# A change to a kernel

A Trainium2 kernel in raw Bass. Each change is traced through the code before it is run; then its result is given, and at the end why.

## The inputs

From the reference program:

~~~python
kernel_name = 'mk_cond_resid_d4_seqx_r4_8ca259'
~~~

The reference program's inputs, by name, type and shape:

~~~text
x: float32 [64, 64, 512]
itok_B_0_3: int32 [64]
itok_B_0_6: int32 [64]
itok_B_0_7: int32 [64]
itok_B_1_198: int32 [64]
L0_cond_W_base: float32 [512, 512]
L0_cond_Wt: float32 [512, 512]
L0_cond_A: float32 [4, 16, 512]
L0_cond_B_w: float32 [4, 512, 16]
L0_cond_Wp: float32 [512, 512]
L0_cond_scaling: float32 [4]
L1_cond_W: float32 [512, 512]
L1_cond_A: float32 [8, 16, 512]
L1_cond_Bm: float32 [8, 512, 16]
L1_cond_scalings: float32 [8]
L2_cond_weights: float32 [8, 64, 64]
L3_cond_weights: float32 [200, 64, 64]
~~~

## The kernel

This version passes the check below. Parts that the changes do not touch are left out, as marked.

~~~python
from contextlib import ExitStack
import concourse.bass as bass
from concourse import mybir
ALU = mybir.AluOpType
ACT = mybir.ActivationFunctionType
F32 = mybir.dt.float32
F32R = mybir.dt.float32r
I32 = mybir.dt.int32
PART = 128
BATCH = 64
SEQ = 64
D = 512
RANK = 16
# ... lines 14 to 17 left out
KC = D // PART
PAIRS = BATCH * SEQ // PART
QUAD = 4
QUADS = PAIRS // QUAD
W3_FIRST = 12
W3_TURN = 4
# ... lines 24 to 26 left out
ZR = 4 * RANK
W2J = E2 * SEQ // PART
def wait(eng, sem, value):
    if not isinstance(value, int) or value > 0:
        eng.wait_ge(sem, value)
def build(nc, x, e0_ids, e1_ids, e2_ids, e3_ids, w_base, w_t, a0, b0, w_p, s0, w1, a1, b1, s1, w2, w3, out):
    ctx = ExitStack()
    with ctx:
        def sb(name, shape, dt=F32, of=ctx):
            return of.enter_context(nc.sbuf_tensor(name, shape, dt))
        def sem(name):
            return ctx.enter_context(nc.semaphore(name))
        v_table = nc.dram_tensor("v_table", [EF * RANK + R1, D], F32, kind="Internal").ap()
        ident = sb("ident", [PART, PART])
        ident2 = sb("ident2", [PART, SEQ])
        blank = sb("blank", [PART, PART])
        owner = sb("owner", [PART, E1])
        ids = sb("ids", [PART, 4, BATCH], I32)
        ids_row = sb("ids_row", [1, 4, BATCH], I32)
        ids_f = sb("ids_f", [1, 4, BATCH], F32R)
        ones_row = sb("ones_row", [1, PART], F32R)
        one = sb("one", [1, PART])
        code_part = sb("code_part", [1, 3, BATCH], I32)
        ef_code = sb("ef_code", [1, PAIRS], I32)
        ef_code2 = sb("ef_code2", [1, PAIRS // 2], I32)
        g_code = sb("g_code", [1, QUADS], I32)
        lane = sb("lane", [PART, PAIRS], I32)
        lane64 = sb("lane64", [PART, PAIRS], I32)
        w3_rows = sb("w3_rows", [PART, PAIRS], I32)
# ... lines 56 to 58 left out
        ef_ids = sb("ef_ids", [PART, 3, BATCH])
        v_rows = sb("v_rows", [PART, 2, QUADS], I32)
        first = ExitStack()
        w1_sb = sb("w1_sb", [PART, KC, KC, PART], of=first)
        wp_sb = sb("wp_sb", [PART, KC, D], of=first)
        first.close()
        g01 = sb("g01", [PART, 2, KC, D], F32R)
        second = ExitStack()
# ... lines 67 to 76 stand in the diff
        yy = [sb(f"yy{u}", [PART, KC, 2, PART], F32R) for u in range(QUAD)]
        wb = sb("wb", [PART, 2, KC, D], F32R)
        g1 = sb("g1", [PART, 2, KC, D], F32R)
        a0_sb = sb("a0_sb", [R0, D])
        a1_sb = sb("a1_sb", [PART, D])
        b0_sb = sb("b0_sb", [PART, E0, KC, RANK])
        b1_sb = sb("b1_sb", [PART, E1, KC, RANK])
        s0_sb = sb("s0_sb", [PART, E0])
        s1_sb = sb("s1_sb", [PART, E1])
        w2_sb = sb("w2_sb", [PART, W2J, SEQ])
        b0_now = sb("b0_now", [PART, KC, E0, RANK])
        b1_by = sb("b1_by", [PART, KC, E1, RANK])
        a0T = sb("a0T", [PART, KC, R0])
        a1T = sb("a1T", [PART, 2, KC, R1], F32R)
        vu = sb("vu", [PART, D])
        v0T = sb("v0T", [PART, KC, 2, R0], F32R)
        gu1T = sb("gu1T", [PART, D])
        v1 = sb("v1", [PART, D])
        cross_sum = sb("cross_sum", [PART, R0])
        cross = sb("cross", [PART, 2, R0])
        v0g1_low = sb("v0g1_low", [R0, D])
        v0g1 = sb("v0g1", [PART, D])
        v_tab = sb("v_tab", [PART, E1 // 2, D])
        u_tab = sb("u_tab", [PART, KC, E0 + E1, RANK])
# ... lines 101 to 118 stand in the diff
        ident2_set = sem("ident2_set")
        ids_in, ids_f_set = sem("ids_in"), sem("ids_f_set")
        ids_spread, ids_set = sem("ids_spread"), sem("ids_set")
        a1_in = sem("a1_in")
        w1_in = [sem(f"w1_in{k}") for k in range(KC)]
        wb_in = [sem(f"wb_in{k}") for k in range(KC)]
        a0_in, wt_in = sem("a0_in"), sem("wt_in")
        wp_in = [sem(f"wp_in{h}") for h in range(2)]
        b0_in, b1_in, w2_in = sem("b0_in"), sem("b1_in"), sem("w2_in")
        w3_in = [sem(f"w3_in{n}") for n in range(3)]
        w3_more = sem("w3_more")
        w1_plus, wb_plus = sem("w1_plus"), sem("wb_plus")
        b_scaled = sem("b_scaled")
        w3_plus = sem("w3_plus")
        setup_ps = sem("setup_ps")
        setup_act = sem("setup_act")
        setup_dve = sem("setup_dve")
        table_out = sem("table_out")
        iota_set, code_step, code_set, rows_set = sem("iota_set"), sem("code_step"), sem("code_set"), sem("rows_set")
        v_rows_set = sem("v_rows_set")
        w2_placed = sem("w2_placed")
        p_done, p_set = sem("p_done"), sem("p_set")
        x_in = [sem(f"x_in{h}") for h in range(2)]
        y_done, yh_set, yl_set = sem("y_done"), sem("yh_set"), sem("yl_set")
        yf_set = sem("yf_set")
        u_placed = sem("u_placed")
        z_done, z_set = sem("z_done"), sem("z_set")
        v_in = sem("v_in")
        v_done = sem("v_done")
        o_done, o_set, o_set_dve = sem("o_done"), sem("o_set"), sem("o_set_dve")
        o_out = [sem(f"o_out{h}") for h in range(2)]
        x_rows = x.rearrange("(n b) s d -> n (b s) d", b=2).rearrange("n p d -> p n d")
        out_rows = out.rearrange("(n b) s d -> n (b s) d", b=2).rearrange("n p d -> p n d")
# ... lines 152 to 158 stand in the diff
                     "g01_0", "g01_1", "g01_2", "g01_3"]
# ... lines 160 to 172 stand in the diff
        def bank_of(name):
            return bank[ORDER[name]]
        block = ctx.enter_context(nc.Block())
        @block.sync
        def _(sp):
# ... lines 178 to 180 left out
            def load_wb(k):
                sp.dma_start(wb_sb[:, k, :], wb_rows[:, k, :]).then_inc(wb_in[k], 16)
            for k in range(KC):
                sp.dma_start(w1_sb[:, k, :, :], w1_rows[:, k, :, :]).then_inc(w1_in[k], 16)
                if k < 2:
                    load_wb(k)
            for h in range(2):
                sp.dma_start(wp_sb[:, 2 * h:2 * h + 2, :], wp_rows[:, 2 * h:2 * h + 2, :]).then_inc(wp_in[h], 16)
            load_wb(2)
            sp.dma_start(a1_sb[:, :], a1.rearrange("f r d -> (f r) d")).then_inc(a1_in, 16)
            sp.dma_start(a0_sb[:, :], a0.rearrange("e r d -> (e r) d")).then_inc(a0_in, 16)
            sp.dma_start(w2_sb[:, :, :], w2.rearrange("e (a j) d -> (e a) j d", j=W2J)).then_inc(w2_in, 16)
            sp.dma_start(s0_sb[:, :], s0.partition_broadcast(PART)).then_inc(b0_in, 16)
            sp.dma_start(b0_sb[:, :, :, :], b0.rearrange("e (p s) r -> p e s r", s=KC)).then_inc(b0_in, 16)
            sp.dma_start(wt_sb[:, :, :], w_t.rearrange("(c p) d -> p c d", p=PART)).then_inc(wt_in, 16)
# ... lines 196 to 207 stand in the diff
                sp.dma_start(out_rows[:, PAIRS - QUAD + u, :], o_sb[:, u, :]).then_inc(o_out[u // 2], 16)
            def store(i, h):
                sp.wait_ge(o_set, 2 * i + h + 1)
# ... lines 211 to 234 stand in the diff
                sp.wait_ge(o_out[h], 16 * (QUADS - 1) + 32)
        @block.gpsimd
        def _(pool):
            nc.gpsimd.memset(ident[:, :], 0.0).then_inc(ones_set, 1)
            nc.gpsimd.iota(lane[:, :], pattern=[[0, PAIRS]], base=0, channel_multiplier=1).then_inc(iota_set, 1)
# ... lines 240 to 243 left out
            nc.gpsimd.affine_select(out=owner[:, :], in_=owner[:, :], compare_op=ALU.is_ge, fill=0.0,
                                    base=0, pattern=[[-RANK, E1]], channel_multiplier=1).then_inc(ones_set, 1)
            pool.wait_ge(ones_set, 3)
            nc.gpsimd.affine_select(out=owner[:, :], in_=owner[:, :], compare_op=ALU.is_ge, fill=0.0,
                                    base=RANK - 1, pattern=[[RANK, E1]], channel_multiplier=-1).then_inc(ident_set, 1)
            def gather_w3(pairs):
                for j in pairs:
                    pool.indirect_dma_start(
                        out=w3_all[:, j, :], out_offset=None, in_=w3_flat,
                        in_offset=bass.IndirectOffsetOnAxis(ap=w3_rows[:, j:j + 1], axis=0)
                    ).then_inc(w3_in[min(j // QUAD, 2)] if j < W3_FIRST else w3_more, 16)
            def fetch_v(i):
                wait(pool, v_done, 2 * QUAD * i)
                for h in range(2):
                    pool.indirect_dma_start(
                        out=v_sel[:, h, :], out_offset=None, in_=v_table,
                        in_offset=bass.IndirectOffsetOnAxis(ap=v_rows[:, h, i:i + 1], axis=0)
                    ).then_inc(v_in, 16)
            def place_u(i, h):
                code = pool.value_load(ef_code2[0:1, bass.ds(QUAD // 2 * i + h, 1)], min_val=0, max_val=(E0 * E1) ** 4 - 1)
                for u in range(2):
                    for b in range(2):
# ... lines 266 to 272 stand in the diff
                pool.wait_ge(wb_in[k], 16)
                blk = wb_sb[:, k, PART * k:PART * k + PART]
                nc.gpsimd.tensor_tensor(blk, blk, ident[:, :], ALU.add).then_inc(wb_plus, 1)
# ... lines 276 to 282 left out
            gather_w3(range(0, 1))
            plus_wb(2)
            gather_w3(range(1, 5))
            plus_wb(3)
# ... lines 287 to 312 stand in the diff
                act.dma_start(ids_row[:, n, :], t.partition_broadcast(1)).then_inc(ids_in, 16)
            def read(name, dst, src):
                act.wait_ge(setup_ps, place[name] + 1)
                nc.scalar.activation(dst, src, ACT.Copy).then_inc(setup_act, 1)
            def high(dst, src):
                nc.scalar.activation(dst, src, ACT.Copy).then_inc(setup_act, 1)
# ... lines 319 to 333 left out
            read("vu", vu[:, :], bank_of("vu"))
# ... lines 335 to 338 left out
                 bank_of("v1").rearrange("p (s n) -> p s n", s=KC))
            act.wait_ge(setup_dve, DVE_DONE["vuT"])
            read("vuT", u_tab[:, :, 0:E0, :].rearrange("p k e r -> p k (e r)"), vuT[:, :, 1, :])
# ... lines 342 to 397 stand in the diff
        @block.vector
        def _(dve):
            def link(ins):
# ... lines 401 to 404 left out
            def find_w3_rows():
                dve.wait_ge(iota_set, 1)
                for b in range(2):
                    half = slice(SEQ * b, SEQ * b + SEQ)
                    link(nc.vector.tensor_scalar(lane64[half, :], lane[half, :], float(-SEQ * b), None, ALU.add))
                    last = nc.vector.scalar_tensor_tensor(
                        out=w3_rows[half, :], in0=ids[half, 3, :].rearrange("p (j b) -> p b j", b=2)[:, b],
                        scalar=float(SEQ), in1=lane64[half, :], op0=ALU.mult, op1=ALU.add)
# ... lines 413 to 415 left out
            def find_row_shift():
# ... lines 417 to 420 left out
                for g in range(4):
                    rows = slice(2 * RANK * g, 2 * RANK * g + 2 * RANK)
                    link(nc.vector.scalar_tensor_tensor(
                        out=row_shift[rows, :], in0=is_e[rows, :], scalar=float(RANK - EF * RANK), in1=lane[rows, 0:1],
# ... lines 425 to 427 left out
            def find_v_rows():
                dve.wait_ge(ids_set, 1)
# ... lines 430 to 434 left out
                for g in range(4):
                    rows = slice(2 * RANK * g, 2 * RANK * g + 2 * RANK)
                    step = 5 - 2 * (g % 2)
                    pick = ef_ids[rows, 2, :].rearrange("p (i c) -> p c i", i=QUADS)[:, g:g + step + 1:step]
                    nc.vector.scalar_tensor_tensor(
                        out=v_rows[rows, :, :], in0=pick, scalar=float(RANK),
                        in1=row_shift[rows, :].unsqueeze(2).to_broadcast([2 * RANK, 2, QUADS]),
                        op0=ALU.mult, op1=ALU.add).then_inc(v_rows_set, 1)
# ... lines 443 to 447 left out
            def read(name, dst, src, in1, op):
                dve.wait_ge(setup_ps, place[name] + 1)
                nc.vector.tensor_tensor(dst, src, in1, op).then_inc(setup_dve, 1)
            def low(dst, src, high, ready):
                dve.wait_ge(setup_act, ACT_DONE[ready])
                nc.vector.tensor_tensor(dst, src, high.bitcast(F32), ALU.subtract).then_inc(setup_dve, 1)
# ... lines 454 to 456 left out
            def low_wb(k):
                if k == 0:
                    dve.wait_ge(setup_dve, DVE_DONE["wb_high_0"])
                    nc.vector.tensor_tensor(wb[:, 1, 0, :], wb_sb[:, 0, :], wb[:, 0, 0, :].bitcast(F32),
                                            ALU.subtract).then_inc(setup_dve, 1)
# ... lines 462 to 467 left out
            nc.vector.tensor_copy(ones_row[:, :], one[:, :]).then_inc(ids_f_set, 1)
            dve.wait_ge(ident_set, 2)
            for b in range(2):
                half = slice(SEQ * b, SEQ * b + SEQ)
# ... lines 472 to 474 left out
            nc.vector.tensor_copy(wb[:, 0, 0, :], wb_sb[:, 0, :]).then_inc(setup_dve, 1)
            low_wb(0)
            low_g1(0)
            dve.wait_ge(ids_in, 64)
            nc.vector.tensor_copy(ids_f[:, :, :], ids_row[:, :, :]).then_inc(ids_f_set, 1)
# ... lines 480 to 486 stand in the diff
            link(nc.vector.scalar_tensor_tensor(out=code_part[:, 0, :], in0=ids_row[:, 1, :], scalar=float(E0),
                                                in1=ids_row[:, 0, :], op0=ALU.mult, op1=ALU.add))
            ef = code_part[:, 0, :].rearrange("p (j b) -> p b j", b=2)
# ... lines 490 to 495 left out
            for to in (code_part[:, 1, 0:BATCH // 2], code_part[:, 2, 0:BATCH // 4], g_code[:, :]):
                two = src.rearrange("p (j b) -> p b j", b=2)
                last = nc.vector.scalar_tensor_tensor(out=to, in0=two[:, 1], scalar=step_of, in1=two[:, 0],
                                                      op0=ALU.mult, op1=ALU.add)
                src, step_of = to, step_of * step_of
                if to.shape[1] > QUADS:
# ... lines 502 to 504 left out
            def copy(name, dst, src):
                dve.wait_ge(setup_ps, place[name] + 1)
                nc.vector.tensor_copy(dst, src).then_inc(setup_dve, 1)
# ... lines 508 to 514 left out
            w2_bank = bank_of("w2T")[0:SEQ, :].rearrange("p (j g a) -> p g a j", j=W2J, g=E2)
            eye = ident[0:SEQ, 0:SEQ].rearrange("p (a j) -> p a j", j=W2J).unsqueeze(1).to_broadcast([SEQ, E2, SEQ // W2J, W2J])
            for b in range(2):
# ... lines 518 to 532 stand in the diff
                    dve.wait_ge(w3_in[i], 16 * QUAD if i < 2 else 16 * (W3_FIRST - 2 * QUAD))
                else:
                    dve.wait_ge(w3_more, 16 * W3_TURN * (i - 2))
                if to is w3_now:
                    wait(dve, p_done, 2 * QUAD * i)
                nc.vector.tensor_tensor(to[:, :, :], w3_all[:, bass.ds(QUAD * i, QUAD), :], ident2[:, :].unsqueeze(1).to_broadcast([PART, QUAD, SEQ]),
                                        ALU.add).then_inc(w3_plus, 1)
            def load_g(i):
                return dve.value_load(g_code[0:1, bass.ds(i, 1)], min_val=0, max_val=E2 ** (2 * QUAD) - 1)
            def place_w2(i, to=w2_sel):
                if to is w2_sel:
                    wait(dve, p_done, 2 * QUAD * i)
                code = load_g(i)
                for u in range(QUAD):
                    for b in range(2):
                        g = (code >> (3 * (2 * u + b))) & (E2 - 1)
                        rows = slice(SEQ * b, SEQ * b + SEQ)
# ... lines 550 to 575 stand in the diff
            place_w2(1, w2_next)
            dve.wait_ge(setup_act, ACT_DONE["v0T"])
            vuT = bank_of("vuT").rearrange("p (k m r) -> p k m r", k=KC, m=2)
# ... lines 579 to 581 left out
            add_w3(0)
            copy("cross", cross_sum[:, :], bank_of("cross")[:, R0:2 * R0])
            dve.wait_ge(setup_dve, DVE_DONE["cross_lows"])
            read("cross", cross_sum[:, :], bank_of("cross")[:, 0:R0], cross_sum[:, :], ALU.add)
            dve.wait_ge(setup_dve, DVE_DONE["cross"])
            nc.vector.tensor_tensor(cross[:, 0, :], cross_sum[:, :], is_e[:, :].to_broadcast([PART, R0]),
                                    ALU.mult).then_inc(setup_dve, 1)
            dve.wait_ge(setup_dve, DVE_DONE["cross_even"])
            nc.vector.tensor_tensor(cross[:, 1, :], cross_sum[:, :], cross[:, 0, :],
                                    ALU.subtract).then_inc(setup_dve, 1)
            add_w3(1, w3_next)
# ... lines 593 to 610 stand in the diff
            turn(QUADS - 1, ahead=False, more=False)
            copy_out(QUADS - 1, 1)
        @block.tensor
        def _(pe):
            def free_bank(name):
                last = None
                for before in list(ORDER)[:place[name]]:
# ... lines 618 to 621 left out
                if last in DVE_DONE:
                    pe.wait_ge(setup_dve, DVE_DONE[last])
            def mm(dst, lhsT, rhs, start, stop):
                return nc.tensor.matmul(dst, lhsT, rhs, start=start, stop=stop)
            def gu1T_part(chunks):
                for k in chunks:
                    for a, b in ((0, 0), (0, 1), (1, 0)):
                        last = mm(bank_of("gu1T"), a1T[:, a, k, :], wb[:, b, k, :],
                                  k == 0 and a == b == 0, k == KC - 1 and a == 1)
                return last
            def flip(name, src, chunks, rows=PART):
                for k in range(chunks):
                    last = nc.tensor.transpose(bank_of(name)[:, rows * k:rows * k + rows],
                                               src[:, PART * k:PART * k + PART], ident[0:rows, 0:rows])
                last.then_inc(setup_ps, 1)
# ... lines 637 to 641 left out
            def g01_high():
                pe.wait_ge(setup_act, ACT_DONE["g1_0"])
                pe.wait_ge(setup_dve, DVE_DONE["wb_high_0"])
                for t in range(KC):
                    g01_part(0, t, ((0, 0),))
            def g01_step(k, blocks=range(KC)):
                pe.wait_ge(setup_dve, max(DVE_DONE[f"g1_{k}"], DVE_DONE[f"wb_low_{k}"]))
                for t in blocks:
                    last = g01_part(k, t, ((0, 1), (1, 0)) if k == 0 else ((0, 0), (0, 1), (1, 0)))
                    if k == KC - 1:
                        last.then_inc(setup_ps, 1)
            def keep_warm(count):
                for _ in range(count):
                    mm(o_ps[3][:, 0:SEQ], blank[:, :], blank[:, 0:SEQ], True, True)
# ... lines 656 to 658 left out
            def flip_w1(k):
# ... lines 660 to 663 left out
                last.then_inc(setup_ps, 1)
            flip_w1(0)
            keep_warm(6)
            g01_high()
# ... lines 668 to 674 stand in the diff
            pe.wait_ge(ids_set, 1)
            flip_w1(3)
            for s in range(KC):
# ... lines 678 to 683 left out
                last.then_inc(setup_ps, 1)
# ... lines 685 to 692 left out
            for n in range(W2J):
                last = nc.tensor.transpose(bank_of("w2T")[0:SEQ, PART * n:PART * n + PART],
                                           w2_sb[:, n, :], ident[:, :])
            last.then_inc(setup_ps, 1)
            g01_step(2)
            free_bank("vu")
            pe.wait_ge(b_scaled, 1)
            pe.wait_ge(setup_dve, DVE_DONE["a0T"])
            pe.wait_ge(setup_act, ACT_DONE["wpT_2"])
            pe.wait_ge(wt_in, 16)
            for s in range(KC):
                mm(bank_of("vu")[0:R0, :], b0_now[:, s, :, :].rearrange("p e r -> p (e r)"), wpT[:, s, :],
                   s == 0, s == KC - 1)
                last = mm(bank_of("vu")[R0:, :], a0T[:, s, :], wt_sb[:, s, :], s == 0, s == KC - 1)
            last.then_inc(setup_ps, 1)
            free_bank("gu1T")
            pe.wait_ge(setup_dve, max(DVE_DONE["a1T"], DVE_DONE["wb_low_1"]))
            gu1T_part(range(0, 2))
            free_bank("vuT")
            pe.wait_ge(setup_act, ACT_DONE["vu"])
            flip("vuT", vu, KC)
            pe.wait_ge(setup_dve, DVE_DONE["wb_low_3"])
            gu1T_part(range(2, KC)).then_inc(setup_ps, 1)
# ... lines 716 to 720 left out
            last.then_inc(setup_ps, 1)
            free_bank("cross")
            pe.wait_ge(setup_dve, DVE_DONE["vuT"])
            for k in range(KC):
                both = (0, v0T[:, k, :, :].rearrange("p h r -> p (h r)"), 2 * R0)
                high = (1, v0T[:, k, 0, :], R0)
                for a, rhs, n in ((high, both) if k == KC - 1 else (both, high)):
                    last = mm(bank_of("cross")[:, 0:n], a1T[:, a, k, :], rhs, k == 0 and a == 0, k == KC - 1 and a == 0)
            last.then_inc(setup_ps, 1)
            free_bank("gu1")
            pe.wait_ge(setup_act, ACT_DONE["gu1T"])
            flip("gu1", gu1T, KC)
# ... lines 733 to 750 stand in the diff
                            to = slice(SEQ * half, SEQ * half + SEQ)
                            col = D // 2 * (u % 2) + SEQ * k
# ... lines 753 to 831 stand in the diff
                both = (0, v0T[:, k, :, :].rearrange("p h r -> p (h r)"), PART)
                high = (1, v0T[:, k, 0, :], R0)
# ... lines 834 to 844 stand in the diff
            for g in range(E1 // 2):
# ... lines 846 to 857 stand in the diff
def kernel(**inputs):
    import numpy as _np
# ... lines 860 to 868 left out
    args.append(nc.dram_tensor("out_dram", (BATCH, SEQ, D), F32, kind="ExternalOutput").ap())
# ... lines 870 to 872 left out
~~~

## The check

Each version is built for the chip and then run in the instruction-level simulator with its race detector on. The run must end, and the outputs must be finite and agree with the reference within bounds. A version can fail by a data race, a semaphore race, a deadlock, NaN or inf, wrong values, a read of memory that it has not written, or a refusal by the build. The simulator fills memory that was never written with NaN and refuses most reads of bytes that still belong to an earlier tile.

## Change 1, to the kernel above

~~~diff
--- before.py
+++ after.py
@@ -67,10 +67,10 @@
         wb_sb = sb("wb_sb", [PART, KC, D], of=second)
         wt_sb = sb("wt_sb", [PART, KC, D], of=second)
         second.close()
-        u_sel = [sb(f"u_sel{n}", [PART, KC, 2, ZR // 2]) for n in range(2)]
+        u_sel = [sb(f"u_sel{n}", [PART, KC, 2, ZR // 2]) for n in range(QUAD)]
         v_sel = sb("v_sel", [PART, 2, D])
         o_sb = sb("o_sb", [PART, QUAD, D])
-        y_all = [sb(f"y_all{n}", [PART, KC, PART]) for n in range(2)]
+        y_all = [sb(f"y_all{n}", [PART, KC, PART]) for n in range(QUAD)]
         third = ExitStack()
         wpT = sb("wpT", [PART, KC, D], of=third)
         third.close()
@@ -101,18 +101,17 @@
         w2T = sb("w2T", [PART, E2, SEQ])
         w3_all = sb("w3_all", [PART, PAIRS, SEQ])
         p_now = sb("p_now", [PART, QUAD, SEQ])
+        p_next = sb("p_next", [PART, QUAD, SEQ])
         w2_sel = sb("w2_sel", [PART, QUAD, SEQ])
         w3_now = sb("w3_now", [PART, QUAD, SEQ])
         w2_next = sb("w2_next", [PART, QUAD, SEQ])
         w3_next = sb("w3_next", [PART, QUAD, SEQ])
         x_raw = sb("x_raw", [PART, QUAD, D])
         z = sb("z", [PART, 2, SEQ])
-        y_ps = ctx.enter_context(nc.psum_tensor("y_ps", [PART, 2, D], F32))
+        y_ps = ctx.enter_context(nc.psum_tensor("y_ps", [PART, QUAD, D], F32))
         o_ps = [ctx.enter_context(nc.psum_tensor(f"o_ps{n}", [PART, D], F32)) for n in range(QUAD)]
-        z_ps = ctx.enter_context(nc.psum_tensor("z_ps", [PART, D], F32))
-        p_ps = ctx.enter_context(nc.psum_tensor("p_ps", [PART, D], F32))
-        bank = [y_ps[:, 0, :], p_ps[:, :], y_ps[:, 1, :], o_ps[2][:, :],
-                o_ps[0][:, :], o_ps[1][:, :], z_ps[:, :], o_ps[3][:, :]]
+        bank = [y_ps[:, 0, :], y_ps[:, 1, :], y_ps[:, 2, :], o_ps[2][:, :],
+                o_ps[0][:, :], o_ps[1][:, :], y_ps[:, 3, :], o_ps[3][:, :]]
         ones_set = sem("ones_set")
         ident_set = sem("ident_set")
         blank_set = sem("blank_set")
@@ -152,7 +151,7 @@
         w3_flat = w3.rearrange("e c d -> (e c) d")
         ORDER = {"g1_0": 0, "g1_1": 1, "g1_2": 2, "g1_3": 6, "wpT_0": 0, "wpT_1": 1, "wpT_2": 2, "wpT_3": 6,
                  "a1T": 0, "a0T": 2, "w2T": 1, "vu": 6, "vuT": 0, "gu1T": 2, "v1": 1, "cross": 6,
-                 "gu1": 2, "v0g1": 6,
+                 "gu1": 2, "v0g1": 0,
                  "g01_0": 4, "g01_1": 5, "v_0": 1, "v_1": 2, "v_2": 0, "v_3": 6, "g01_2": 3, "g01_3": 7}
         ACT_STEPS = ["g1_0", "g1_1", "wb_high_1", "g1_2", "g1_3", "wpT_0", "wb_high_2", "wpT_2", "a1T", "wb_high_3",
                      "vu", "v0T", "gu1T", "v1", "vuT", "gu1", "v0g1", "v0g1_both",
@@ -160,13 +159,19 @@
         DVE_STEPS = ["wb_high_0", "wb_low_0", "g1_0", "g1_1", "wb_low_1", "g1_2", "g1_3",
                      "wpT_1", "wb_low_2", "wpT_3", "a0T", "a1T", "w2T_0", "w2T", "wb_low_3",
                      "vuT", "cross_lows", "cross", "cross_even", "cross_odd", "v0g1",
-                     "v_3", "v_2", "v_1", "v_0",
+                     "v_1", "v_3", "v_0", "v_2",
                      "g01_0", "g01_1", "g01_2", "g01_3"]
         ACT_DONE = {name: n + 1 for n, name in enumerate(ACT_STEPS)}
         DVE_DONE = {name: n + 1 for n, name in enumerate(DVE_STEPS)}
         place = {name: n for n, name in enumerate(ORDER)}
         def y_of(u):
-            return y_ps[:, :, D // 2 * (u % 2):D // 2 * (u % 2) + D // 2].rearrange("p b (k t) -> p b k t", k=KC)
+            at = D // 2 * (u % 2)
+            return y_ps[:, u // 2 * 2:u // 2 * 2 + 2, at:at + D // 2].rearrange("p b (k t) -> p b k t", k=KC)
+        def p_bank(i):
+            at = D // 2 if isinstance(i, int) and i == 1 else 0
+            return y_ps[:, 1, at:at + QUAD * SEQ]
+        def y_order(u):
+            return (u + 2) % QUAD + 1
         def z_rows(u, b):
             at = SEQ // 2 * (2 * (u % 2) + (b + u // 2) % 2)
             return slice(at, at + SEQ // 2)
@@ -196,12 +201,13 @@
             load_wb(3)
             sp.dma_start(s1_sb[:, :], s1.partition_broadcast(PART)).then_inc(b1_in, 16)
             sp.dma_start(b1_sb[:, :, :, :], b1.rearrange("e (p s) r -> p e s r", s=KC)).then_inc(b1_in, 16)
-            def load(i, h):
-                wait(sp, y_done, QUAD * (i - 1) + 2 * h + 2)
-                sp.dma_start(x_raw[:, 2 * h:2 * h + 2, :],
+            def load(i, h, to=x_raw):
+                if to is x_raw:
+                    wait(sp, y_done, QUAD * (i - 1) + QUAD - 2 * h if not isinstance(i, int) or i > 0 else 0)
+                sp.dma_start(to[:, 2 * h:2 * h + 2, :],
                              x_rows[:, bass.ds(QUAD * i + 2 * h, 2), :]).then_inc(x_in[h], 16)
             def store_last(u):
-                if u == 1:
+                if u % 2 == 1 and u < QUAD - 1:
                     sp.wait_ge(o_set_dve, 2 * (QUADS - 1) + 1)
                 else:
                     sp.wait_ge(o_set, 2 * (QUADS - 1) + (u + 1) // 2 + 1)
@@ -211,24 +217,29 @@
                 sp.wait_ge(o_set_dve, 2 * i + h + 1)
                 sp.dma_start(out_rows[:, bass.ds(QUAD * i + 2 * h, 2), :],
                              o_sb[:, 2 * h:2 * h + 2, :]).then_inc(o_out[h], 16)
-            for h in range(2):
+            for h in (1, 0):
                 load(0, h)
+            sp.wait_ge(setup_ps, place["vu"] + 1)
+            sp.wait_ge(setup_dve, DVE_DONE["wb_low_3"])
+            for h in (1, 0):
+                load(1, h, o_sb)
             sp.wait_ge(setup_act, ACT_DONE["v1"])
             sp.dma_start(v_table[EF * RANK:, :], v1[:, :]).then_inc(table_out, 16)
-            sp.wait_ge(setup_dve, DVE_DONE["v_0"])
+            sp.wait_ge(setup_dve, DVE_DONE["v_2"])
             sp.dma_start(v_table[0:EF * RANK, :].rearrange("(g p) d -> p g d", p=PART), v_tab[:, :, :]).then_inc(table_out, 16)
-            load(1, 0)
-            load(1, 1)
-            load(2, 0)
-            def turn(i, loads=2):
-                for h in range(2):
-                    store(i - 1, h)
-                    if loads > h:
-                        load(i + 1 + h, 1 - h)
+            for h in (1, 0):
+                load(2, h)
+            store(0, 0)
+            def turn(i, more=True):
+                store(i - 1, 1)
+                if more:
+                    for h in (1, 0):
+                        load(i + 2, h)
+                store(i, 0)
             with sp.Fori(1, QUADS - 2) as i:
                 turn(i)
-            turn(QUADS - 2, 1)
-            turn(QUADS - 1, 0)
+            turn(QUADS - 2, more=False)
+            store(QUADS - 2, 1)
             for u in range(QUAD):
                 store_last(u)
             for h in range(2):
@@ -266,7 +277,7 @@
                         at = 5 * (2 * u + b)
                         for part, e in ((0, (code >> at) & (E0 - 1)), (1, ((code >> (at + 2)) & (E1 - 1)) + E0)):
                             nc.gpsimd.tensor_copy(
-                                u_sel[u][:, :, b, RANK * part:RANK * part + RANK],
+                                u_sel[2 * h + u][:, :, b, RANK * part:RANK * part + RANK],
                                 u_tab[:, :, bass.ds(e, 1), :].rearrange("p k a r -> p k (a r)")
                             ).then_inc(u_placed, 1)
             def plus_wb(k):
@@ -287,26 +298,29 @@
             gather_w3(range(5, W3_FIRST - 1))
             pool.wait_ge(code_set, 1)
             pool.wait_ge(setup_act, ACT_DONE["gu1"])
-            place_u(0, 0)
+            for h in range(2):
+                place_u(0, h)
             gather_w3(range(W3_FIRST - 1, W3_FIRST))
-            for i in range(QUADS):
-                pool.wait_ge(z_done, 2 * i + 1)
-                place_u(i, 1)
-                pool.wait_ge(y_done, QUAD * i + 4)
-                if i == 0:
-                    pool.wait_ge(table_out, 32)
-                    pool.wait_ge(v_rows_set, 4)
-                fetch_v(i)
+            def gather_turn(i):
                 first = W3_FIRST + W3_TURN * i
                 if first < PAIRS:
                     wait(pool, w3_more, 16 * W3_TURN * i)
-                    gather_w3(range(first, first + 1))
-                if i < QUADS - 1:
-                    pool.wait_ge(z_done, 2 * i + 2)
-                    place_u(i + 1, 0)
-                    if first < PAIRS:
-                        pool.wait_ge(y_done, QUAD * (i + 1) + 2)
-                        gather_w3(range(first + 1, first + W3_TURN))
+                    gather_w3(range(first, first + W3_TURN))
+            pool.wait_ge(z_done, 1)
+            place_u(1, 0)
+            pool.wait_ge(y_done, 2 * QUAD)
+            pool.wait_ge(table_out, 32)
+            pool.wait_ge(v_rows_set, 4)
+            fetch_v(0)
+            gather_turn(0)
+            place_u(1, 1)
+            fetch_v(1)
+            for i in range(1, QUADS - 1):
+                pool.wait_ge(z_done, i + 1)
+                place_u(i + 1, 0)
+                fetch_v(i + 1)
+                gather_turn(i)
+                place_u(i + 1, 1)
         @block.scalar
         def _(act):
             for n, t in enumerate((e0_ids, e1_ids, e2_ids, e3_ids)):
@@ -342,56 +356,60 @@
             read("gu1", u_tab[:, :, E0:, :].rearrange("p k f r -> p k (f r)"),
                  bank_of("gu1").rearrange("p (k r) -> p k r", k=KC))
             def high_y(i, u):
-                act.wait_ge(yf_set, QUAD * i + u + 1)
+                act.wait_ge(yf_set, QUAD * i + y_order(u))
                 wait(act, o_done, QUAD * (i - 1) + u + 1)
-                nc.scalar.activation(yy[u][:, :, 0, :], y_all[u % 2][:, :, :], ACT.Copy).then_inc(yh_set, 1)
+                nc.scalar.activation(yy[u][:, :, 0, :], y_all[u][:, :, :], ACT.Copy).then_inc(yh_set, 1)
             def copy_p(i):
                 act.wait_ge(p_done, 2 * QUAD * (i + 1))
-                wait(act, y_done, QUAD * i)
-                nc.scalar.activation(p_now[:, :, :], p_ps[:, 0:QUAD * SEQ].rearrange("p (n d) -> p n d", d=SEQ),
+                to = p_next if isinstance(i, int) and i == 1 else p_now
+                if to is p_now:
+                    wait(act, y_done, QUAD * i)
+                nc.scalar.activation(to[:, :, :], p_bank(i).rearrange("p (n d) -> p n d", d=SEQ),
                                      ACT.Copy).then_inc(p_set, 1)
-            def copy_z(i, h):
-                act.wait_ge(z_done, 2 * i + h + 1)
+            def copy_z(i):
+                act.wait_ge(z_done, i + 1)
                 wait(act, v_done, 2 * QUAD * i)
-                nc.scalar.activation(z[:, h, :], z_ps[:, 0:SEQ], ACT.Copy).then_inc(z_set, 1)
-            def copy_out(i, u):
-                act.wait_ge(v_done, 2 * QUAD * (i + 1))
+                nc.scalar.activation(z[:, :, :], y_ps[:, 0, 0:2 * SEQ].rearrange("p (h t) -> p h t", h=2),
+                                     ACT.Copy).then_inc(z_set, 1)
+            def copy_out(i, u, by=None):
+                if by is None:
+                    act.wait_ge(o_done, QUAD * i + u + 1)
+                else:
+                    act.wait_ge(v_done, by)
                 wait(act, o_out[u // 2], 16 * i)
                 nc.scalar.activation(o_sb[:, u, :], o_ps[u][:, :], ACT.Copy).then_inc(o_set, 1)
-            def turn(i, first=False):
-                if not first:
-                    for u in (0, 2):
-                        copy_out(i - 1, u)
-                copy_z(i, 0)
-                copy_p(i + 1)
-                for u in range(2, QUAD):
-                    high_y(i, u)
-                copy_z(i, 1)
-                for u in range(2):
-                    high_y(i + 1, u)
-            copy_p(0)
+            def turn(i, more=True):
+                if more:
+                    copy_p(i + 1)
+                high_y(i, 3)
+                copy_z(i)
+                if more:
+                    high_y(i + 1, 0)
+                    copy_out(i, 0)
+                    high_y(i + 1, 1)
+                    copy_out(i, 2)
+                    high_y(i + 1, 2)
+            for i in range(2):
+                copy_p(i)
             read("v0g1", v0g1_low[:, :], bank_of("v0g1")[R0:, :])
             act.wait_ge(setup_dve, DVE_DONE["v0g1"])
             high(v0g1[R0:, :], v0g1[0:R0, :])
-            def read_g01(k):
+            for k in range(KC):
                 read(f"g01_{k}", g01[:, 0, k, :], bank_of(f"g01_{k}"))
-            high_y(0, 0)
-            for k in range(2):
-                read_g01(k)
-            high_y(0, 1)
-            for k in range(2, KC):
-                read_g01(k)
-            turn(0, first=True)
+            for u in range(2):
+                high_y(0, u)
+            copy_z(0)
+            for u in range(2, QUAD):
+                high_y(0, u)
+            for u in range(3):
+                high_y(1, u)
+            for u in (0, 2):
+                copy_out(0, u, by=2 * QUAD)
             with act.Fori(1, QUADS - 1) as i:
                 turn(i)
-            for u in (0, 2):
-                copy_out(QUADS - 2, u)
-            copy_z(QUADS - 1, 0)
-            for u in range(2, QUAD):
-                high_y(QUADS - 1, u)
-            copy_z(QUADS - 1, 1)
-            for u in (0, 2):
-                copy_out(QUADS - 1, u)
+            turn(QUADS - 1, more=False)
+            copy_out(QUADS - 1, 0, by=2 * QUAD * QUADS)
+            copy_out(QUADS - 1, 2)
             act.wait_ge(o_done, PAIRS)
             act.wait_ge(o_out[1], 16 * (QUADS - 1))
             nc.scalar.activation(o_sb[:, QUAD - 1, :], o_ps[QUAD - 1][:, :], ACT.Copy).then_inc(o_set, 1)
@@ -480,7 +498,7 @@
             low_g1(1)
             low_wb(1)
             dve.wait_ge(ids_spread, 1)
-            nc.vector.tensor_copy(ids[:, :, :].rearrange("p n b -> p (n b)"), z_ps[:, 0:4 * BATCH]).then_inc(ids_set, 1)
+            nc.vector.tensor_copy(ids[:, :, :].rearrange("p n b -> p (n b)"), y_ps[:, 3, 0:4 * BATCH]).then_inc(ids_set, 1)
             dve.wait_ge(ids_set, 1)
             find_w3_rows()
             low_g1(2)
@@ -518,15 +536,15 @@
                 read("w2T", w2T[SEQ * b:SEQ * b + SEQ, :, :].rearrange("p g (a j) -> p g a j", j=W2J), w2_bank, eye, ALU.add)
             low_wb(3)
             def copy_y(i, u):
-                dve.wait_ge(y_done, QUAD * i + u // 2 * 2 + 2)
-                wait(dve, z_done, 2 * i + u // 2)
-                wait(dve, yl_set, QUAD * i + u - 1)
-                nc.vector.tensor_copy(y_all[u % 2][:, :, :].rearrange("p k (b t) -> p b k t", b=2),
+                dve.wait_ge(y_done, QUAD * i + (2 if u >= 2 else QUAD))
+                wait(dve, z_done, i)
+                wait(dve, yl_set, QUAD * (i - 1) + u + 1)
+                nc.vector.tensor_copy(y_all[u][:, :, :].rearrange("p k (b t) -> p b k t", b=2),
                                       y_of(u)).then_inc(yf_set, 1)
             def low_y(i, u):
                 dve.wait_ge(yh_set, QUAD * i + u + 1)
                 wait(dve, o_done, QUAD * (i - 1) + u + 1)
-                nc.vector.tensor_tensor(yy[u][:, :, 1, :], y_all[u % 2][:, :, :],
+                nc.vector.tensor_tensor(yy[u][:, :, 1, :], y_all[u][:, :, :],
                                         yy[u][:, :, 0, :].bitcast(F32), ALU.subtract).then_inc(yl_set, 1)
             def add_w3(i, to=w3_now):
                 if isinstance(i, int) and i < 3:
@@ -550,26 +568,27 @@
                         nc.vector.tensor_copy(to[rows, u, :],
                                               w2T[rows, bass.ds(g, 1), :].rearrange("p a c -> p (a c)")
                                               ).then_inc(w2_placed, 1)
-            def copy_out(i, u):
-                dve.wait_ge(v_done, 2 * QUAD * (i + 1))
+            def copy_out(i, u, by=None):
+                if by is None:
+                    dve.wait_ge(o_done, QUAD * i + u + 1)
+                else:
+                    dve.wait_ge(v_done, by)
                 wait(dve, o_out[u // 2], 16 * i)
                 nc.vector.tensor_copy(o_sb[:, u, :], o_ps[u][:, :]).then_inc(o_set_dve, 1)
-            def pass_y(i, h):
-                for u in range(2 * h, 2 * h + 2):
-                    copy_y(i, u)
-                for u in range(2 * h, 2 * h + 2):
-                    low_y(i, u)
-            def turn(i, first=False, ahead=True, more=True):
-                if not first:
-                    for u in (1, 3):
-                        copy_out(i - 1, u)
-                pass_y(i, 1)
+            def turn(i, ahead=True, more=True):
+                copy_out(i - 1, 3)
+                low_y(i, 3)
+                if more:
+                    for u in (2, 3, 0, 1):
+                        copy_y(i + 1, u)
                 if ahead:
                     place_w2(i + 2)
+                    add_w3(i + 2)
                 if more:
-                    pass_y(i + 1, 0)
-                if ahead:
-                    add_w3(i + 2)
+                    low_y(i + 1, 0)
+                    copy_out(i, 1)
+                    low_y(i + 1, 1)
+                    low_y(i + 1, 2)
             dve.wait_ge(setup_dve, DVE_DONE["w2T"])
             dve.wait_ge(code_set, 1)
             place_w2(0)
@@ -593,18 +612,26 @@
             find_v_rows()
             dve.wait_ge(setup_act, ACT_DONE["v0g1"])
             read("v0g1", v0g1[0:R0, :], bank_of("v0g1")[0:R0, :], v0g1_low[:, :], ALU.add)
-            for u in range(2):
-                copy_y(0, u)
-            low_y(0, 0)
             dve.wait_ge(setup_act, ACT_DONE["v0g1_both"])
-            for g in (3, 2, 1, 0):
+            for g in (1, 3, 0, 2):
                 read(f"v_{g}", v_tab[:, g, :], bank_of(f"v_{g}"), v0g1[:, :], ALU.add)
             def low_g01(t):
                 read_low(f"g01_{t}", g01[:, 1, t, :], bank_of(f"g01_{t}"), g01[:, 0, t, :])
-            for k in range(KC):
+            for u in (2, 3, 0, 1):
+                copy_y(0, u)
+            low_g01(0)
+            low_y(0, 0)
+            for k in range(1, KC):
                 low_g01(k)
-            low_y(0, 1)
-            turn(0, first=True)
+            for u in range(1, QUAD):
+                low_y(0, u)
+            for u in (2, 3, 0, 1):
+                copy_y(1, u)
+            place_w2(2)
+            add_w3(2)
+            for u in range(3):
+                low_y(1, u)
+            copy_out(0, 1, by=2 * QUAD)
             with dve.Fori(1, QUADS - 2) as i:
                 turn(i)
             turn(QUADS - 2, ahead=False)
@@ -668,7 +695,7 @@
             flip_w1(1)
             g01_step(0)
             pe.wait_ge(ids_f_set, 2)
-            mm(z_ps[:, 0:4 * BATCH], ones_row[:, :], ids_f[:, :, :].rearrange("p n b -> p (n b)"),
+            mm(y_ps[:, 3, 0:4 * BATCH], ones_row[:, :], ids_f[:, :, :].rearrange("p n b -> p (n b)"),
                True, True).then_inc(ids_spread, 1)
             flip_w1(2)
             g01_step(1)
@@ -733,18 +760,17 @@
             def token_ready(i):
                 pe.wait_ge(w2_placed, 2 * QUAD * (i + 1))
                 pe.wait_ge(w3_plus, i + 1)
-                wait(pe, p_set, i)
             def token_mix(i):
                 w2_of, w3_of = (w2_next, w3_next) if isinstance(i, int) and i == 1 else (w2_sel, w3_now)
                 for u in range(QUAD):
                     for b in range(2):
                         rows = slice(SEQ * b, SEQ * b + SEQ)
-                        mm(p_ps[rows, SEQ * u:SEQ * u + SEQ], w2_of[rows, u, :], w3_of[rows, u, :],
+                        mm(p_bank(i)[rows, SEQ * u:SEQ * u + SEQ], w2_of[rows, u, :], w3_of[rows, u, :],
                            True, True).then_inc(p_done, 1)
             def mix_ready(i, h):
                 pe.wait_ge(x_in[h], 16 * (i + 1))
                 pe.wait_ge(p_set, i + 1)
-            def mix(h):
+            def mix(h, x_of=x_raw, p_of=p_now):
                 for u in range(2 * h, 2 * h + 2):
                     for k in range(KC):
                         for half in range(2):
@@ -753,79 +779,58 @@
                             d = PART * k + SEQ * half
                             for b in range(2):
                                 rows = slice(SEQ * b, SEQ * b + SEQ)
-                                last = mm(y_ps[to, b, col:col + SEQ], x_raw[rows, u, d:d + SEQ], p_now[rows, u, :],
+                                last = mm(y_ps[to, 2 * h + b, col:col + SEQ], x_of[rows, u, d:d + SEQ], p_of[rows, u, :],
                                           True, True)
                     last.then_inc(y_done, 1)
-            def bank_free(i, u):
-                wait(pe, o_set if u % 2 == 0 else o_set_dve, 2 * (i - 1) + u // 2 + 1)
-            def apply(i, u, ready=None, first=False, behind_v=False):
-                if not behind_v:
-                    bank_free(i, u)
+            def apply(i, u, first=False, behind_v=False):
                 pe.wait_ge(yl_set, QUAD * i + u + 1)
                 for k in range(KC):
                     if first:
                         pe.wait_ge(setup_dve, DVE_DONE[f"g01_{k}"])
                     mm(o_ps[u][:, :], yy[u][:, k, 0, :], g01[:, 0, k, :], k == 0 and not behind_v, False)
                     mm(o_ps[u][:, :], yy[u][:, k, 0, :], g01[:, 1, k, :], False, False)
-                    if k == KC - 1 and ready is not None:
-                        ready()
                     last = mm(o_ps[u][:, :], yy[u][:, k, 1, :], g01[:, 0, k, :], False, behind_v and k == KC - 1)
                 last.then_inc(o_done, 1)
-            def close_ready(i, h):
-                pe.wait_ge(z_set, 2 * i + h + 1)
+            def v_ready(i):
+                pe.wait_ge(z_set, i + 1)
                 pe.wait_ge(v_in, 16 * 2 * (i + 1))
-            def close(last=False):
+                wait(pe, o_set, 2 * i)
+                wait(pe, o_set_dve, 2 * i)
+            def add_v(opened):
                 for u in range(QUAD):
-                    opens = last and u == QUAD - 1
                     for b in range(2):
                         rows, to = z_rows(u, b), slice(SEQ * b, SEQ * b + SEQ)
                         mm(o_ps[u][to, :], z[rows, u // 2, :], v_sel[rows, u // 2, :],
-                           opens, not opens).then_inc(v_done, 1)
-            def reduce_ready(i, h):
-                pe.wait_ge(yf_set, QUAD * i + 2 * h + 2)
-                pe.wait_ge(u_placed, 4 * (QUAD * i + 2 * h + 2))
-                wait(pe, z_set, 2 * i + h)
-            def reduce(h):
-                for k in range(KC):
-                    for u in range(2 * h, 2 * h + 2):
-                        for b in range(2):
-                            done = mm(z_ps[z_rows(u, b), 0:SEQ], u_sel[u % 2][:, k, b, :],
-                                      y_all[u % 2][:, k, SEQ * b:SEQ * b + SEQ], k == 0, k == KC - 1)
+                           u >= opened, u < opened).then_inc(v_done, 1)
+            def reduce_ready(i):
+                pe.wait_ge(yf_set, QUAD * i + QUAD)
+                pe.wait_ge(u_placed, 4 * QUAD * (i + 1))
+            def reduce():
+                for h in range(2):
+                    for k in range(KC):
+                        for u in range(2 * h, 2 * h + 2):
+                            for b in range(2):
+                                done = mm(y_ps[z_rows(u, b), 0, SEQ * h:SEQ * h + SEQ], u_sel[u][:, k, b, :],
+                                          y_all[u][:, k, SEQ * b:SEQ * b + SEQ], k == 0, k == KC - 1)
                 done.then_inc(z_done, 1)
-            def turn(i, first=False, last=False):
-                reduce_ready(i, 0)
-                mix_ready(i, 1)
-                if not last:
-                    token_ready(i + 1)
-                reduce(0)
-                if first:
-                    pe.wait_ge(setup_dve, DVE_DONE["v_1"])
+            def turn(i):
+                token_ready(i + 1)
+                reduce_ready(i)
+                token_mix(i + 1)
+                reduce()
+                mix_ready(i + 1, 1)
                 mix(1)
-                if first:
-                    pe.wait_ge(setup_dve, DVE_DONE["v_0"])
-                if not last:
-                    token_mix(i + 1)
-                apply(i, 0, first=first)
-                apply(i, 1)
-                reduce_ready(i, 1)
-                if not last:
-                    mix_ready(i + 1, 0)
-                reduce(1)
-                if last:
-                    def v_ready():
-                        bank_free(i, QUAD - 1)
-                        close_ready(i, 1)
-                    apply(i, 2, v_ready)
-                    close(last=True)
-                    apply(i, 3, behind_v=True)
-                else:
-                    mix(0)
-                    apply(i, 2)
-                    apply(i, 3, lambda: close_ready(i, 1))
-                    close()
+                mix_ready(i + 1, 0)
+                pe.wait_ge(z_set, i + 1)
+                mix(0)
+                v_ready(i)
+                add_v(0)
+                for u in range(QUAD):
+                    apply(i, u, behind_v=True)
             pe.wait_ge(setup_act, ACT_DONE["v1"])
-            token_ready(0)
-            token_mix(0)
+            for i in range(2):
+                token_ready(i)
+                token_mix(i)
             free_bank("v0g1")
             pe.wait_ge(setup_dve, DVE_DONE["g1_3"])
             for k in range(KC):
@@ -834,11 +839,9 @@
                 for b, lhsT, n in ((high, both) if k == KC - 1 else (both, high)):
                     last = mm(bank_of("v0g1")[0:n, :], lhsT, g1[:, b, k, :], k == 0 and b == 0, k == KC - 1 and b == 0)
             last.then_inc(setup_ps, 1)
+            g01_step(3, range(0, 2))
             pe.wait_ge(setup_act, ACT_DONE["gu1"])
-            mix_ready(0, 0)
-            mix(0)
-            g01_step(3, range(0, 2))
-            pe.wait_ge(yf_set, 2)
+            pe.wait_ge(p_set, 2)
             pe.wait_ge(setup_dve, DVE_DONE["cross_odd"])
             for g in range(E1 // 2):
                 free_bank(f"v_{g}")
@@ -846,12 +849,36 @@
                 rows = slice(2 * RANK * g, 2 * RANK * g + 2 * RANK)
                 mm(bank_of(f"v_{g}"), cross[rows, :, :].rearrange("p f r -> p (f r)"), v1[rows, :],
                    True, True).then_inc(setup_ps, 1)
-            g01_step(3, range(2, KC))
+            g01_step(3, range(2, 3))
+            mix_ready(0, 1)
             pe.wait_ge(setup_dve, DVE_DONE["v_3"])
-            turn(0, first=True)
+            mix(1)
+            mix_ready(0, 0)
+            pe.wait_ge(setup_dve, DVE_DONE["v_2"])
+            mix(0)
+            g01_step(3, range(3, KC))
+            reduce_ready(0)
+            reduce()
+            mix_ready(1, 1)
+            mix(1, o_sb, p_next)
+            mix_ready(1, 0)
+            pe.wait_ge(z_set, 1)
+            mix(0, o_sb, p_next)
+            for u in range(3):
+                apply(0, u, first=True)
+            v_ready(0)
+            add_v(3)
+            apply(0, 3, behind_v=True)
             with pe.Fori(1, QUADS - 1) as i:
                 turn(i)
-            turn(QUADS - 1, last=True)
+            reduce_ready(QUADS - 1)
+            reduce()
+            pe.wait_ge(o_set, 2 * (QUADS - 1))
+            apply(QUADS - 1, 0)
+            v_ready(QUADS - 1)
+            add_v(1)
+            for u in range(1, QUAD):
+                apply(QUADS - 1, u, behind_v=True)
 _INS = ['x', 'itok_B_0_3', 'itok_B_0_6', 'itok_B_0_7', 'itok_B_1_198',
         'L0_cond_W_base', 'L0_cond_Wt', 'L0_cond_A', 'L0_cond_B_w', 'L0_cond_Wp', 'L0_cond_scaling',
         'L1_cond_W', 'L1_cond_A', 'L1_cond_Bm', 'L1_cond_scalings', 'L2_cond_weights', 'L3_cond_weights']
~~~

### Trace

1. Hunks in order.
- `u_sel` and `y_all` grow from 2 to 4 buffers; the overlay of `wb_sb`/`wt_sb` shifts.
- `p_next` is added. `y_ps` takes four banks; `z_ps` and `p_ps` go, and `bank` is renamed accordingly.
- ORDER puts v0g1 in bank entry 0, and the DVE v order becomes 1,3,0,2.
- `y_of`, `p_bank` and `y_order` are new or changed.
- SP: loads run h=1 then h=0, and `load(1, h, o_sb)` is issued early on `x_in[h]`. Stores are reordered.
- Pool: `place_u` and `fetch_v` are re-timed, with one `z_done` per quad.
- ACT and DVE: copies, splits and prologues are reordered.
- PE: `token_ready` loses its `p_set` wait. `mix`, `reduce`, `add_v`, `apply`, the prologue and the tail change.

2. Space and overlay. `second` held wb_sb at 0-8 KiB and wt_sb at 8-16 KiB. With a stack layout, u_sel takes 0-4, v_sel 4-8, o_sb 8-16 and y_all 16-24. Growth is 2+4+1 = 7 KiB, and the printed tensors sum to about 160 KiB, far below 208. PSUM is 4+4 banks, exactly eight.
Does u_sel overwrite live wb_sb? `place_u(0, h)` follows ACT "gu1", which follows `gu1T_part(range(2, KC))`, and that waited for `wb_low_3`. Closed.
Does the early x load overwrite live wt_sb? SP waits for `setup_ps` at `place["vu"] + 1`, after the last matmul reading wt_sb. Closed.

3. y counts. `mix(1)` and `mix(0)` add 2 each to `y_done`. For i=0, copy_y of u=2,3 waits for 2 and u=0,1 waits for 4. yf order is 2,3,0,1, and `y_order` gives 3,4,1,2 for u=0..3, which matches. For i=3, high_y(3,0) waits for 15, met by the third copy of that quad. yh and yl keep order 0,1,2,3. y_all[u] reuse is held by `wait(dve, z_done, i)` and `yl_set`. Closed.

4. z shares bank 0. `reduce_ready(i)` waits for yf 4i+4, so the y banks have been read. Within one h the four groups own four quadrants, so no `start` clears an open group; h=1 opens after h=0 ends. `mix(0)` follows `z_set` i+1, so copy_z has left the bank. Closed.

5. Output accumulation. `add_v(0)` opens all four banks and `apply(..., behind_v=True)` adds and stops. `add_v(3)` closes 0..2 and opens 3; the tail's `add_v(1)` does the same with one. Bank reuse waits for `o_set` and `o_set_dve` at 2i, through `v_ready`, except that the tail's `apply(QUADS - 1, 0)` waits for `o_set` 14 directly; two copies per engine in each earlier quad agree. Closed.

6. Pool. Each quad needs 16 `u_placed`, and two place_u calls give 16. Pool's `y_done` 8 needs mix of quad 1, which needs `z_set` 1 and x in o_sb, neither waiting on fetch_v. For i=6, fetch_v(7) waits for v_done 56, given by add_v(0) in PE's turn(6). `gather_turn(i)` waits for w3_more 64i, so only four counts are outstanding above a met threshold. No cycle appears.

7. x loads. The SP stream is load(0,1), load(0,0), two waits, then load(1,1,o_sb), load(1,0,o_sb). Each increments `x_in[h]` by 16. The consumer is `pe.wait_ge(x_in[h], 16 * (i + 1))`: 16 for quad 0 and 32 for quad 1.
Can load(1,1) supply part of the first 16? In the old code, load(1,0) waited for y_done 2, after PE had consumed x_in[0] at 16. Now `if to is x_raw` skips that wait.
The replacements are `setup_ps` vu and `wb_low_3`. The vu matmuls wait for b_scaled, a0T, wpT_2 and wt_in; the low split concerns wb. No printed line among them waits for `x_in`, whose first wait is `mix_ready(0, 1)`, later on PE.
So load(0,1) and load(1,1) can be in flight together with one counter. The Trainium skill's DMA page says completion is not FIFO per issuing engine, and two in-flight DMAs sharing a semaphore can let a threshold pass before the first has landed. Nine counts from load 0 plus seven from load 1 meet 16. This stays open as a semaphore race on both `x_in[1]` and `x_in[0]`.

8. Does a later load repair it? load(2,h) is behind y_done 6 or 8, after quad 1 has consumed 32, so later trips are clean. The first threshold remains ambiguous. The passing code gives w1, wb, wp and x separate semaphores per piece, and groups that share one are awaited at their whole sum, as with `ids_in` 64. Threshold 16 with 32 outstanding breaks that form.

9. Token banks. `token_mix(0)` writes y_ps bank 1 columns 0-255; `token_mix(1)` writes columns 256-511 of the same bank. ACT copy_p(0) starts at p_done 8 and reads bank 1. Does PE wait for it before the second token_mix? `wait(pe, p_set, i)` is deleted, and `token_ready(1)` waits only for w2_placed 16 and w3_plus 2, both from DVE. `p_set` 2 is awaited only later, before the v tables.
Disjoint columns do not help: the PSUM page counts a PE write beside an ACT read of one bank and quadrant as a collision. The overlap depends on when add_w3(1) finishes, but no order exists. This is a second fault, of the bank kind.

10. Other places. mix(1) writes banks 2,3 during copy_z of bank 0, so they stay apart. In the loop, token_mix(i+1) follows the yf wait and mix_ready demands p_set i+2 before y writes bank 1. o_sb written by copy_out(0) is behind v_done 8 or, for u=3, `o_done` 4, both after the mixes that read o_sb. store(0,0) follows the copies.

11. Two orders are missing. Load(1,h) is issued from the vu point, ahead of the token mixes, and shares `x_in[h]` with load(0,h) on every schedule without an intervening wait. The bank overlap of step 9 comes later and depends on ACT against DVE timing. The semaphore race is the likelier first report, with the bank conflict close behind.

Verdict before the run: it fails with a semaphore race (chance of passing: 23 in 100).

### Result

The version failed with a data race.

~~~text
PsumBankConflict: PSUM bank conflict (core 0): PE WRITE(y_ps) and the earlier Activation READ(y_ps) both use PSUM bank 1, partitions 0-31, and nothing orders them: the earlier instruction is Activation instruction #21 and engine PE is only synchronized with Activation instructions through #18.
Prior Instruction I-2053 : ACT Activation wait:S[p_done]>=8 out=[dt.float32@p_now_set:[[256, 128], [1, 256]]] in=[dt.float32@y_ps_set+512:[[2048, 128], [1, 256]], 0, 1, 0] func=ActivationFunctionType.Copy  update:S[p_set]++1
Current Instruction I-3123 :  PE Matmult wait:S[w3_plus]>=2 out=[dt.float32@y_ps_set+768:[[2048, 64], [1, 64]]] in=[dt.float32@w3_next_set:[[256, 64], [1, 64]], dt.float32@w2_next_set:[[256, 64], [1, 64]]] start_tensor_calc=True stop_tensor_calc=True tile_size=(64, 64) tile_position=(0, 0)  update:S[p_done]++1
~~~

## Trying a fix

Step 9 found this: ACT's `copy_p(0)`, released by `p_done` 8, reads bank 1 at offset 512 while PE's `token_mix(1)`, released by `w3_plus` 2, writes offset 768. PE needs `p_set` 1 between them. Step 7's missing order on `x_in` is mended too, on SP.

~~~diff
--- before.py
+++ after.py
@@ -223,4 +223,5 @@
             sp.wait_ge(setup_dve, DVE_DONE["wb_low_3"])
             for h in (1, 0):
+                sp.wait_ge(x_in[h], 16)
                 load(1, h, o_sb)
             sp.wait_ge(setup_act, ACT_DONE["v1"])
@@ -831,4 +832,5 @@
             for i in range(2):
                 token_ready(i)
+                wait(pe, p_set, i)
                 token_mix(i)
             free_bank("v0g1")
~~~

`p_set` 1 comes from `copy_p(0)`, which needs only the first eight `p_done`, so the wait orders the bank and closes no cycle. In the loop, `mix_ready` already supplies that order. SP's wait for 16 puts the second loads' increments after the counted ones, without needing PE. Counts and space stay the same. The remaining risk is a later fault hidden by the early stop, in the changed prologue or in left-out lines. Chance of passing: 77 in 100.

The patched version passed the check.

The pass bears out the `p_set` wait; the patched version was not run on a chip. The `x_in` hunk was never run alone, so its need is not proven. The forecast's "needs only the first eight `p_done`" is false: in ACT's order `copy_p(0)` also follows `read("gu1", ...)`, whose `flip("gu1", gu1T, KC)` stands earlier on PE. The patch cures the fault, giving up `token_mix(1)` beside `copy_p(0)` and quad 1's loads beside quad 0's of the same half.

## Why change 1 failed

The deciding rule is in the PSUM page of the Trainium skill: ordering goes by bank and 32-partition quadrant, so disjoint columns do not help. Before the change, PE waited for `p_set` 1 in `mix_ready(0, 0)` and again through `wait(pe, p_set, i)` in `token_ready`, both ahead of `token_mix(1)`, which kept it behind the copy.

A chip is exposed too. By that page an overlapping PE write and ACT read raises `PSUM_COLLISION`, and the read mostly returns wrong data. Whether the two meet in time depends on when DVE's second `add_w3` finishes (not run).

The trace in hindsight. Step 9 found the reported fault exactly. Step 11 went wrong by ranking it second: "The bank overlap of step 9 comes later and depends on ACT against DVE timing." The PE stream was not consulted for the ranking. There, `token_mix(1)` stands ahead of `mix_ready(0, 1)`, the first `x_in` wait, so PE meets the bank pair first. Nor did the ranking need an overlap in time: the message objects because "nothing orders them", and step 9 had already established that no order exists. Step 6 has a slip of count: above the met threshold up to four gathers are outstanding, each raising `w3_more` by 16, so up to 64 counts and not four. Its conclusion stands.

The shared count of steps 7 and 8 was never reported, because the first run stopped earlier and the patched version already holds the SP wait. From the code it is likely real. An increment that a wait did not count is safe when it is ordered after the wait or after the increments that the wait counted. Those of `load(1, h, o_sb)` had neither order; `sp.wait_ge(x_in[h], 16)` supplies the second.

To carry over. When a PE wait on an evacuation semaphore is deleted because the next matmuls use other columns, check whether those columns share a PSUM bank and quadrant with the pending read. When two unordered pairs are found and one engine holds the later side of both, that engine's program order is the first guide to which is reported; both still need an order.
